# Vision transformer tower with EMA attention and expert-choice mixture of experts

A Trainium2 kernel in raw Bass, and a series of changes to it. Each change is traced through the code, then its result is given.

Five engine programs run side by side and are ordered only by semaphores wrapped in `Count`, whose `wait(eng, n)` asks for the cumulative count of events 0 to n. In the first phase `run` walks the class token and then rows of two 512-column groups through stages, while the sync engine refills the two halves of `XS` with image rows and stores `O` and `XR`. A row is traced with either integer or symbolic `i`, so looped rows share one traced body per engine. In the second phase `XS` is carved into views for the experts: tokens are picked per expert, gathered, passed through two matmuls with a Gelu, weighted by `val`, and scatter-added into the output. Most buffers with a leading index of 2 alternate by parity or by `h`.

## The inputs

The reference program's inputs, by name, type and shape:

~~~text
x: float32 [128, 3, 224, 224]
L0_tok_W: float32 [128, 2352]
L0_tok_b: float32 [128]
L0_tok_class_token: float32 [1, 128]
L0_tok_pos_embed: float32 [65, 128]
L0_attn_proj_v_w: float32 [256, 128]
L0_attn_proj_v_b: float32 [256]
L0_attn_proj_mx_w: float32 [640, 128]
L0_attn_proj_mx_b: float32 [640]
L0_attn_proj_h_w: float32 [128, 256]
L0_attn_proj_h_b: float32 [128]
L0_attn_qk_weight: float32 [2, 128]
L0_attn_qk_bias: float32 [2, 128]
L0_attn_damping_factor: float32 [128, 4, 1]
L0_attn_decay_factor: float32 [128, 4, 1]
L0_attn_ema_expansion: float32 [128, 4, 1]
L0_attn_ema_kernel_proj: float32 [128, 4]
L0_attn_ema_residual_w: float32 [128]
L0_attn_rel_pos_bias_w: float32 [1023]
L0_attn_ln_w: float32 [128]
L0_attn_ln_b: float32 [128]
L0_ffn_Wr: float32 [128, 8]
L0_ffn_W1: float32 [8, 128, 512]
L0_ffn_b1: float32 [8, 512]
L0_ffn_W2: float32 [8, 512, 128]
L0_ffn_b2: float32 [8, 128]
~~~

## The kernel

This version passes the check below. Parts that the changes do not touch are left out, as marked.

~~~python
import concourse.bass as bass
from concourse import mybir
from contextlib import ExitStack
class Count:
    def __init__(self, sem, per=1):
        self.sem = sem
        self.per = per
    def wait(self, eng, n, k=None, apart=None):
        value = n * self.per + (self.per if k is None else k)
        if isinstance(value, int) and value <= 0:
            return
        eng.wait_ge(self.sem, value)
        if apart and not isinstance(value, int):
            eng.sem_inc(apart.sem, 1)
class Group:
    def __init__(self, row, g, u, tiles, position, parity, stored):
        self.row = row
        self.g = g
        self.u = u
        self.tiles = tiles
        self.position = position
        self.parity = parity
        self.stored = stored
        self.cols = tiles * 128
def vit_tower(nc, x, tok_w, tok_b, cls_token, pos_embed, proj_v_w, proj_v_b, proj_mx_w, proj_mx_b,
# ... lines 26 to 30 left out
    ALU = mybir.AluOpType
    ACT = mybir.ActivationFunctionType
    AX = mybir.AxisListType
    ds = bass.ds
    B, C, IMG, _ = x.shape
    SEQ, D = pos_embed.shape
    NP = 8
    PATCH = IMG // NP
    V = proj_v_w.shape[0]
    VC = V // 128
    QK = qk_weight.shape[1]
    HEADS = damping.shape[1]
    MAXPOS = (rel_pos_w.shape[0] + 1) // 2
    E, _, FF = w1.shape
    FC = FF // 128
    CAP = 1024
    NTOK = B * SEQ
    EPS = 1e-5
    QSCALE = QK ** -0.5
    EMA_SCALE = HEADS ** -0.5
    ROW = D + E
    PASSES = (PATCH * C) // 4
    REST = PATCH - PASSES
    KROWS = 96 + PATCH
    HALF = B // 2
    SLAB = HALF * IMG
    NCOL = HALF * NP
    ctx = ExitStack()
    with ctx:
        def sb(name, shape, dt=F32):
            return ctx.enter_context(nc.sbuf_tensor(name, shape, dt))
        def count(name, per=1):
            return Count(ctx.enter_context(nc.semaphore(name)), per)
        XS = sb("XS", [128, 2, SLAB])
        WT = sb("WT", [128, PASSES, D])
        ident = sb("ident", [128, 128])
        VT = sb("VT", [128, 120])
# ... lines 68 to 81 left out
        LG = sb("LG", [128, E, SEQ])
        tokT = sb("tokT", [128, NP, B])
        H = sb("H", [128, 2, 4, D])
        X = sb("X", [128, 4, D])
        XT = sb("XT", [128, 2, 512])
        Vv = sb("Vv", [128, 2, 4, V])
        Y = sb("Y", [128, 2, 512])
        ET = sb("ET", [128, 2, 512])
        QKT = sb("QKT", [128, 512])
        QT = sb("QT", [128, 512])
        GT = sb("GT", [128, 2, VC, 512])
        TH = sb("TH", [128, 2, 512])
        S = sb("S", [128, 2, 4, 128])
        PT = sb("PT", [128, 512])
        G = sb("G", [128, VC, 512])
        HR = sb("HR", [128, 512])
        OT = X[:, :, :].rearrange("p t n -> p (t n)")
        O = sb("O", [128, 2, 4, D])
        XR = sb("XR", [128, 2, 4, ROW])
# ... lines 101 to 112 left out
        WN = slab1[:, 0:C * PATCH * PATCH]
        WP = slab1[:, 2352:2352 + PASSES * 128].rearrange("p (t k) -> p t k", t=PASSES)
# ... lines 115 to 118 left out
        VN = slab1[:, at + 2 * V + 640:at + 2 * V + 640 + D]
# ... lines 120 to 124 left out
        def vcol(n):
            return VT[:, n:n + 1]
        flat = XS[:, :, :].rearrange("p a b -> p (a b)")
        spot = [0]
        def view(cols, dt=F32):
            a = spot[0]
            words = cols if dt != BF16 else (cols + 1) // 2
            spot[0] += words
            v = flat[:, a:a + words]
            return v if dt == F32 else v.bitcast(dt)
        W1s = view(2 * FF).rearrange("p (a f) -> p a f", a=2)
        W2s = view(2 * FF).rearrange("p (a c d) -> p a c d", a=2, c=FC)
        R = view(520)
        Dm = view(520)
        junk = view(520)
        EX = view(520)
        S1 = view(520)
        EQ = view(520)
        CE = view(520)
        SLR = view(520)
        SL = view(E * SEQ).rearrange("p (e s) -> p e s", e=E)
# ... lines 146 to 148 left out
        HI = view((E + 1) * SEQ + 1, BF16)[:, 0:(E + 1) * SEQ].rearrange("p (e s) -> p e s", s=SEQ)
        LO = view((E + 1) * SEQ + 1, BF16)[:, 0:(E + 1) * SEQ].rearrange("p (e s) -> p e s", s=SEQ)
# ... lines 151 to 153 left out
        io32 = view(32, BF16)
        ioP = view(66, BF16)
        iob = view(1)
        IX = view(32, I32)
        IXf = view(64)
        IDX = view(2 * 8, I32).rearrange("p (a k) -> p a k", a=2)
        IDXs = view(2 * 8, I32).rearrange("p (a k) -> p a k", a=2)
        XG = view(2 * 8 * ROW).rearrange("p (a k r) -> p a k r", a=2, k=8)
        XGT = view(2 * 512).rearrange("p (a n) -> p a n", a=2)
        HT = view(2 * FC * 512).rearrange("p (a f n) -> p a f n", a=2, f=FC)
        YT = view(2 * 512).rearrange("p (a n) -> p a n", a=2)
        OW = view(2 * 8 * D).rearrange("p (a k d) -> p a k d", a=2, k=8)
        blk = view(128)
        ones = view(128)
        low = view(128)
        sel0 = view(E)
        econst = view(8)
        vdiff = view(2 * 8).rearrange("p (a k) -> p a k", a=2)
        vexp = view(2 * 8).rearrange("p (a k) -> p a k", a=2)
        val = view(2 * 8).rearrange("p (a k) -> p a k", a=2)
        small = view(32)
        smalli = view(8, I32)
        mrow = view(128)
        MB = view(E)
        IS = view(E)
        msel = view(2 * E)
        assert spot[0] <= 2 * SLAB
        bank = [ctx.enter_context(nc.psum_tensor(f"bank{n}", [128, 512], F32)) for n in range(8)]
        TOK = [bank[0], bank[1]]
        TB0, TB1 = bank[2], bank[3]
        VB = [bank[4], bank[5]]
        DB0, DB1 = bank[6], bank[7]
        rows_d = nc.dram_tensor("token_rows", [NTOK, ROW], F32, kind="Internal").ap()
        lg_d = nc.dram_tensor("logits_scratch", [B, E, SEQ], F32, kind="Internal").ap()
        slot_d = nc.dram_tensor("slot_scratch", [E, NTOK], F32, kind="Internal").ap()
        idx_d = nc.dram_tensor("index_scratch", [E, CAP], I32, kind="Internal").ap()
# ... lines 190 to 212 left out
        pe_V, dve_V = count("pe_V", 2), count("dve_V", 2)
        act_E, dve_E, relu_E = count("act_E"), count("dve_E", 8), count("relu_E")
        pe_D, act_D, pool_D = count("pe_D", 4), count("act_D", 4), count("pool_D", 2)
        pe_S, dve_S, act_S = count("pe_S"), count("dve_S", 2), count("act_S")
# ... lines 217 to 246 left out
        kept = count("kept")
        val_d, val_p, val_r = count("val_d"), count("val_p"), count("val_r")
        pe_gt, act_gt = count("pe_gt"), count("act_gt")
        pe_hid, act_hid = count("pe_hid", FC), count("act_hid", FC)
        pe_y, dve_y = count("pe_y"), count("dve_y")
        pe_yt, dve_ow = count("pe_yt"), count("dve_ow")
        emptied = {"T": act_T, "P": act_P, "Q": act_Q, "X": act_X, "L": act_L, "R": act_R,
                   "H": act_H}
        before = {
            "T": {0: ("Q", -1), 1: ("T", -1), None: None},
            "P": {0: ("T", 1), 1: ("P", -1), None: ("T", 0)},
# ... lines 258 to 261 left out
        }
        def bank_free(eng, stage, gr):
            user = before[stage][gr.u]
            if user:
                emptied[user[0]].wait(eng, gr.g + user[1])
        CLS = Group(None, 0, None, 1, 0, 0, 0)
        def groups(i):
            return (Group(i - 1, 2 * i - 1, 0, 4, 8 * i - 7, 1, i - 1), Group(i - 1, 2 * i, 1, 4, 8 * i - 3, 0, i))
        ORDER = [("T", 0), ("T", 1), ("G", 1, 0), ("N", 0), ("N", 1), ("X", 0), ("X", 1), ("G", 1, 1), ("V", 0),
# ... lines 271 to 274 left out
        CLS_ORDER = [("T",), ("N",), ("X",), ("G", 1, 0), ("V",), ("E",), ("G", 1, 1), ("D",), ("S",), ("G", 1, 2),
                     ("Z",), ("P",), ("O",), ("K", 0), ("H",), ("L",), ("G", 0, 0), ("M",), ("Q",), ("G", 0, 1),
                     ("R",), ("G", 0, 2), ("K", 1)]
        def schedule(i, attention, tokens, more):
            keep = []
            for s, *w in CLS_ORDER if attention == "cls" else ORDER:
                if s == "K":
                    if tokens:
                        keep.append((s, (w[0], i)))
                elif s == "G":
                    if tokens if w[0] else more:
                        keep.append((s, (w[0], w[1], i if w[0] else i + 1)))
                else:
                    keep.append((s, (groups(i)[w[0]] if w else CLS,)))
            return keep
        block = ctx.enter_context(nc.Block())
        def run(eng, stages, tokens_at=None):
            def iteration(i, attention, tokens, more):
                for s, w in schedule(i, attention, tokens, more):
                    if s in stages:
                        stages[s](*w)
                    if tokens_at and tokens and s not in "KG":
                        tokens_at(s, w[0], i)
            iteration(0, "cls", True, True)
            iteration(1, "groups", True, True)
            with eng.Fori(2, NP - 1) as i:
                iteration(i, "groups", True, True)
            iteration(NP - 1, "groups", True, False)
            iteration(NP, "groups", False, False)
        @block.sync
        def _(sp):
            def load_slab(half, hy):
                for c in range(C):
                    sp.dma_start(
                        XS[32 * c:32 * c + PATCH, half, :].rearrange("p (b w) -> p b w", b=HALF),
                        x[HALF * half:HALF * half + HALF, c, ds(hy * PATCH, PATCH), :].rearrange("b p w -> p b w")
                    ).then_inc(load[half].sem, 16)
            def gap_rows(half):
                for c in range(C):
                    sp.dma_start(
                        XS[32 * c + PATCH:32 * c + 32, half, :].rearrange("p (a z) -> p a z", z=448),
                        zeros[0:4, :].unsqueeze(1).to_broadcast([4, SLAB // 448, 448])
                    ).then_inc(gaps_done.sem, 16)
# ... lines 318 to 324 left out
            def store(gr):
                dve_M.wait(sp, gr.g, 3)
                sp.dma_start(out[:, ds(gr.position, gr.tiles), :], O[:, gr.parity, 0:gr.tiles, :])\
                    .then_inc(out_stored[gr.parity].sem, 16)
                act_R.wait(sp, gr.g, apart=passed_sp)
                sp.dma_start(rows_v[:, ds(gr.position, gr.tiles), :], XR[:, gr.parity, 0:gr.tiles, :])\
                    .then_inc(row_stored[gr.parity].sem, 16)
            def iteration(i, gs, more):
                if more:
                    pe_tok[0].wait(sp, i)
                    load_slab(0, i + 1)
                for gr in gs:
                    store(gr)
                if more:
                    pe_tok[1].wait(sp, i)
                    load_slab(1, i + 1)
            iteration(0, [CLS], True)
            iteration(1, groups(1), True)
            with sp.Fori(2, NP - 1) as i:
                iteration(i, groups(i), True)
            iteration(NP - 1, groups(NP - 1), False)
            def load_experts(h, e):
                sp.dma_start(W1s[:, h, :], w1[ds(e, 1), :, :].rearrange("e d f -> d (e f)")).then_inc(w_in[h].sem, 16)
                sp.dma_start(W2s[:, h, :, :], w2[ds(e, 1), :, :].rearrange("e (c f) d -> f (e c) d", f=128))\
                    .then_inc(w_in[h].sem, 16)
            pe_tok[0].wait(sp, NP - 1)
            pe_tok[1].wait(sp, NP - 1)
            for h in range(2):
                load_experts(h, h)
            for gr in groups(NP):
                store(gr)
            act_R.wait(sp, 2 * NP)
            sp.dma_start(lg_d, LG[:, :, :]).then_inc(lg_out.sem, 16)
            lg_out.wait(sp, 0)
            for e in range(E):
                sp.dma_start(R[16 * e:16 * e + 16, :].rearrange("c (b s) -> c b s", s=SEQ),
# ... lines 361 to 365 left out
            def indices(e, h):
                dve_C.wait(sp, e)
                sp.dma_start(idx_d[ds(e, 1), :].rearrange("e (h l) -> (e h) l", l=32), IX[0:32, :])\
                    .then_inc(ix_out.sem, 16)
                ix_out.wait(sp, e, apart=passed_sp)
                kept.wait(sp, e - 2)
                sp.dma_start(IDX[:, h, :], idx_d[ds(e, 1), :].rearrange("e (q k) -> (e q) k", k=8))\
                    .then_inc(ix_in.sem, 16)
            def expert(e, h, lists, load):
                if lists:
                    indices(e + 2, h)
                if load:
                    pe_y.wait(sp, 2 * e - 1)
                    load_experts(1 - h, e + 1)
            indices(0, 0)
            indices(1, 1)
            expert(0, 0, True, False)
            expert(1, 1, True, True)
            with sp.Fori(1, E // 2 - 1) as j:
                expert(2 * j, 0, True, True)
                expert(2 * j + 1, 1, True, True)
            expert(E - 2, 0, False, True)
            out_stored[0].wait(sp, NP)
            out_stored[1].wait(sp, NP - 1)
            row_stored[0].wait(sp, NP)
            row_stored[1].wait(sp, NP - 1)
        @block.gpsimd
        def _(pool):
# ... lines 394 to 402 left out
            def rstd(done, per, mv, rs, gr):
                p, n = gr.parity, gr.tiles
                pool.tensor_scalar(rs[:, p, 0:n], mv[:, p, 0:n, 1], EPS, None, ALU.add).then_inc(done.sem, 1)
                done.wait(pool, gr.g, 1)
                pool.tensor_tensor(rs[:, p, 0:n], rs[:, p, 0:n], neghalf[:, 0:n], ALU.pow).then_inc(done.sem, 1)
            def stage_N(gr):
                dve_T.wait(pool, gr.g, apart=passed)
                rstd(pool_N, 2, mvA, rsA, gr)
            def stage_X(gr):
                dve_N.wait(pool, gr.g)
                h = H[:, gr.parity, 0:gr.tiles, :]
                pool.tensor_tensor(h, h, lnb[:, :].unsqueeze(1).to_broadcast([128, gr.tiles, D]), ALU.add)\
                    .then_inc(pool_B.sem, 1)
# ... lines 416 to 423 left out
            def stage_H(gr):
                n = gr.cols
                act_H.wait(pool, gr.g)
                pool.tensor_tensor(HR[:, 0:n], HR[:, 0:n], XT[:, gr.parity, 0:n], ALU.subtract)\
                    .then_inc(pool_H.sem, 1)
            def stage_L(gr):
                dve_L.wait(pool, gr.g, apart=passed)
                rstd(pool_L, 2, mvB, rsB, gr)
            def stage_M(gr):
                dve_M.wait(pool, gr.g, apart=passed)
                rstd(pool_M, 2, mvC, rsC, gr)
            consts_done.wait(pool, 0)
            run(pool, {"N": stage_N, "X": stage_X, "D": stage_D, "H": stage_H, "L": stage_L, "M": stage_M})
            pe_tok[1].wait(pool, NP - 1)
            pe_tok[0].wait(pool, NP - 1)
            pool.memset(blk, 1.0)
            pool.memset(ones, 1.0)
            pool.memset(sel0, 0.0)
            pool.memset(econst, 2.718281828459045)
            pool.iota(io32, pattern=[[1, 32]], base=0, channel_multiplier=0, allow_small_or_imprecise_dtypes=True)
            pool.iota(ioP[:, 0:SEQ], pattern=[[1, SEQ]], base=0, channel_multiplier=0,
# ... lines 445 to 455 left out
            pool.affine_select(out=low, in_=blk, compare_op=ALU.is_gt, fill=0.0, base=0,
                               pattern=[[1, 128]], channel_multiplier=-1)
            pool.affine_select(out=sel0, in_=sel0, compare_op=ALU.not_equal, fill=1.0, base=0,
                               pattern=[[-16, E]], channel_multiplier=1).then_inc(ffn_consts.sem, 1)
            def positions(e):
                oh_l.wait(pool, e)
                pe_C.wait(pool, e - 1)
                pool.tensor_tensor(OHn[:, :, 1, :], OHl, ioP[:, 0:SEQ].unsqueeze(2).to_broadcast([128, SEQ, 32]),
                                   ALU.mult).then_inc(oh_p.sem, 1)
            def gather(e, h):
                ix_in.wait(pool, e, apart=passed)
                for k in range(8):
                    pool.indirect_dma_start(out=XG[:, h, k, :], out_offset=None, in_=rows_d,
                                            in_offset=bass.IndirectOffsetOnAxis(ap=IDX[:, h, k:k + 1], axis=0))\
                        .then_inc(gathered[h].sem, 16)
            def weights(e, h):
                val_d.wait(pool, e)
                pool.tensor_tensor(vexp[:, h, :], econst, vdiff[:, h, :], ALU.pow).then_inc(val_p.sem, 1)
            def keep(e, h):
                pool.tensor_copy(IDXs[:, h, :], IDX[:, h, :]).then_inc(kept.sem, 1)
                kept.wait(pool, e, apart=passed)
            def scatter(e, h):
                for k in range(8):
                    if k % 4 == 0:
                        dve_ow.wait(pool, 2 * e + k // 4, apart=passed)
                    pool.indirect_dma_start(out=out_flat, in_=OW[:, h, k, :], in_offset=None,
                                            out_offset=bass.IndirectOffsetOnAxis(ap=IDXs[:, h, k:k + 1], axis=0),
                                            compute_op=ALU.add).then_inc(scattered.sem, 16)
            def expert(e, h, before, lists, hots, last=False):
                if before:
                    scattered.wait(pool, e - 2, apart=passed)
                keep(e, h)
                if before:
                    scatter(e - 1, 1 - h)
                if not last:
                    weights(e + 1, 1 - h)
                if lists:
                    pe_gt.wait(pool, 2 * e + 1, apart=passed)
                    gather(e + 2, h)
                if hots:
                    positions(e + 3)
            positions(0)
            positions(1)
            row_stored[0].wait(pool, NP)
            row_stored[1].wait(pool, NP - 1)
            out_stored[0].wait(pool, NP)
            out_stored[1].wait(pool, NP - 1)
            gather(0, 0)
            gather(1, 1)
            weights(0, 0)
            positions(2)
            expert(0, 0, False, True, True)
            expert(1, 1, True, True, True)
            with pool.Fori(1, E // 2 - 1) as j:
                expert(2 * j, 0, True, True, True)
                expert(2 * j + 1, 1, True, True, True)
            expert(E - 2, 0, True, False, False)
            expert(E - 1, 1, True, False, False, last=True)
            scattered.wait(pool, E - 2)
            scatter(E - 1, 1)
            scattered.wait(pool, E - 1)
        @block.scalar
        def _(act):
            vectors = [(tok_b, R_TOKB, 1), (proj_v_b, R_BV, VC), (proj_mx_b, R_BMX, 5), (proj_h_b, R_BH, 1),
                       (qk_weight, R_QKW, 2), (qk_bias, R_QKB, 2), (ema_residual, R_OMEGA, 1),
                       (b1, R_B1, E * FC), (b2, R_B2, E), (pos_embed, R_POS, SEQ), (cls_token, R_CLS, 1)]
            for v, row, n in vectors:
                src = v.rearrange("(a n) -> a n", n=128) if len(v.shape) == 1 else \
                    v.rearrange("a (k n) -> (a k) n", n=128)
                act.dma_start(VN[row:row + n, :], src).then_inc(v_loaded.sem, 16)
            act.dma_start(WvN, proj_v_w.rearrange("(k p) d -> p k d", p=128)).then_inc(m_loaded.sem, 16)
            act.dma_start(WmN, proj_mx_w.rearrange("(k p) d -> p k d", p=128)).then_inc(m_loaded.sem, 16)
            act.dma_start(WhN, proj_h_w).then_inc(m_loaded.sem, 16)
            for n, v in enumerate((damping, decay, ema_expansion)):
                act.dma_start(ema_in[:, n, :], v.rearrange("d h o -> d (h o)")).then_inc(c_loaded.sem, 16)
# ... lines 531 to 557 left out
            def copy(dst, src, done):
                act.activation(dst, src, ACT.Copy).then_inc(done.sem, 1)
            def tiles(t, gr):
                return t[:, gr.parity, 0:gr.tiles, :]
            def ps3(b, gr):
                return b[:, 0:gr.cols].rearrange("p (t n) -> p t n", n=128)
            def stage_T(gr):
                pe_T.wait(act, gr.g)
                pool_B.wait(act, gr.g - 2)
                dve_M.wait(act, gr.g - 2)
                copy(tiles(H, gr), ps3(TB0, gr), act_T)
            def stage_X(gr):
                pe_X.wait(act, gr.g)
                dve_H.wait(act, gr.g - 2)
                copy(XT[:, gr.parity, 0:gr.cols], TB1[:, 0:gr.cols], act_X)
            def stage_E(gr):
                n, p = gr.cols, gr.parity
                act_X.wait(act, gr.g)
                pe_H.wait(act, gr.g - 2)
                act.activation(ET[:, p, 0:n], XT[:, p, 0:n], ACT.Copy, scale=vcol(R_OMEGA)).then_inc(act_E.sem, 1)
                dve_E.wait(act, gr.g)
                act.activation(ET[:, p, 0:n], ET[:, p, 0:n], ACT.Relu).then_inc(relu_E.sem, 1)
            def stage_D(gr):
# ... lines 581 to 601 left out
            def stage_P(gr):
                pe_P.wait(act, gr.g)
                pe_O.wait(act, gr.g - 1)
                copy(PT[:, 0:gr.cols], TB0[:, 0:gr.cols], act_P)
            def stage_H(gr):
                n = gr.cols
                pe_H.wait(act, gr.g)
                dve_H.wait(act, gr.g - 1)
                act.activation(HR[:, 0:n], DB1[:, 0:n], ACT.Relu, bias=derived[:, 2:3]).then_inc(act_H.sem, 1)
            def stage_L(gr):
                pe_L.wait(act, gr.g)
                out_stored[gr.parity].wait(act, gr.stored - 1)
                dve_Q.wait(act, gr.g - 2)
                copy(tiles(O, gr), ps3(TB1, gr), act_L)
            def stage_Q(gr):
                pe_Q.wait(act, gr.g)
                pe_R.wait(act, gr.g - 1)
                copy(X2T[:, 0:gr.tiles, :], ps3(TB0, gr), act_Q)
            def stage_R(gr):
                p, n = gr.parity, gr.tiles
                pe_R.wait(act, gr.g, apart=passed)
                lg = TB1[:, 0:n * E].rearrange("p (t e) -> p t e", e=E)
                copy(XR[:, p, 0:n, D:ROW], lg, act_R)
                copy(LG[:, :, ds(gr.position, n)].rearrange("p e t -> p t e"), lg, act_R)
            def stage_G(slab, c, hy):
                load[slab].wait(act, hy)
                dst = XS[96:KROWS, slab, :].rearrange("p (n q) -> p n q", q=PATCH)
                src = XS[32 * c:32 * c + PATCH, slab, :].rearrange("p (n q) -> p n q", q=PATCH)
                copy(dst[:, :, REST * c:REST * c + REST], src[:, :, PASSES:PATCH], pack[slab])
# ... lines 631 to 636 left out
            def one_hot_images(e):
                oh_l.wait(act, e)
                pe_C.wait(act, e - 1)
                act.activation(OHn[:, :, 0, :], OHl, ACT.Copy, scale=iob).then_inc(oh_b.sem, 1)
            def transposed(n, h):
                pe_gt.wait(act, n)
                pe_hid.wait(act, n - 2)
                copy(XGT[:, h, :], bank[1][:, :], act_gt)
            def hidden(n, h, e):
                for f in range(FC):
                    pe_hid.wait(act, n, f + 1)
                    pe_y.wait(act, n - 2, apart=passed)
                    act.activation(HT[:, h, f, :], bank[3 + f][:, :], ACT.Gelu,
                                   bias=VT[:, ds(R_B1 + FC * e + f, 1)]).then_inc(act_hid.sem, 1)
            def expert(e, hots, last):
                hidden(2 * e, 0, e)
                transposed(2 * e + 1, 1)
                if hots:
                    one_hot_images(e + 3)
                hidden(2 * e + 1, 1, e)
                if not last:
                    transposed(2 * e + 2, 0)
            one_hot_images(0)
            one_hot_images(1)
            one_hot_images(2)
            transposed(0, 0)
            expert(0, True, False)
            expert(1, True, False)
            with act.Fori(1, E // 2 - 1) as j:
                expert(2 * j, True, False)
                expert(2 * j + 1, True, False)
            expert(E - 2, False, False)
            expert(E - 1, False, True)
        @block.vector
        def _(dve):
            steps = [0]
            def chain(ins):
                steps[0] += 1
                ins.then_inc(dve_pro.sem, 1)
                dve_pro.wait(dve, steps[0] - 1)
# ... lines 677 to 704 left out
            def normalise(dst, src, mv, rs, gr):
                for t in range(gr.tiles):
                    last = dve.tensor_scalar(dst(t), src(t), mv[:, gr.parity, t, 0:1], rs[:, gr.parity, t:t + 1],
                                             ALU.subtract, ALU.mult)
                return last
# ... lines 710 to 723 left out
            def stage_K(half, hy):
                pe_tok[half].wait(dve, hy)
                pe_T.wait(dve, 2 * hy)
                dve.scalar_tensor_tensor(
                    out=tokT[:, :, HALF * half:HALF * half + HALF].rearrange("p w b -> p b w"),
                    in0=TOK[half][:, :].rearrange("p (b w) -> p b w", w=NP), scalar=vcol(R_TOKB),
                    in1=VT[:, ds(R_POS + 1 + hy * NP, NP)].unsqueeze(1).to_broadcast([128, HALF, NP]),
                    op0=ALU.add, op1=ALU.mult).then_inc(dve_K[half].sem, 1)
            def stage_T(gr):
                act_T.wait(dve, gr.g)
                statistics("T", lambda t: H[:, gr.parity, t, :], mvA, dve_T, gr, 1)
            def stage_N(gr):
                pool_N.wait(dve, gr.g)
                pe_X.wait(dve, gr.g - 1)
                pe_R.wait(dve, gr.g - 1 if gr.u != 1 else gr.g - 2)
                normalise(lambda t: X[:, t, :], lambda t: H[:, gr.parity, t, :], mvA, rsA, gr)\
                    .then_inc(dve_N.sem, 1)
# ... lines 741 to 745 left out
                        c = slice(128 * k, 128 * k + 128)
                        ins = dve.tensor_tensor(Vv[:, gr.parity, 0, c], VB[k][:, 0:128], nbv[:, c], ALU.max)
                    else:
                        ins = dve.tensor_tensor(Vv[:, gr.parity, 2 * k:2 * k + 2, :],
                                                VB[k][:, :].rearrange("p (t v) -> p t v", v=V),
                                                nbv[:, :].unsqueeze(1).to_broadcast([128, 2, V]), ALU.max)
                    ins.then_inc(dve_V.sem, 1)
            def stage_E(gr):
                n, p = gr.cols, gr.parity
                act_X.wait(dve, gr.g)
                def scan(h):
                    dve.tensor_tensor_scan(Y[:, h % 2, 0:n], qdec[:, h, 0:n], XT[:, p, 0:n], 0.0, ALU.mult, ALU.add)\
                        .then_inc(dve_E.sem, 1)
                def add(h, done):
                    dve_E.wait(dve, gr.g, done)
                    dve.scalar_tensor_tensor(out=ET[:, p, 0:n], in0=Y[:, h % 2, 0:n], scalar=ema_c[:, h:h + 1],
                                             in1=ET[:, p, 0:n], op0=ALU.mult, op1=ALU.add).then_inc(dve_E.sem, 1)
                dve_E.wait(dve, gr.g - 1)
                scan(0)
                scan(1)
                act_E.wait(dve, gr.g)
                add(0, 1)
                add(1, 3)
                scan(2)
                dve_E.wait(dve, gr.g, 4)
                scan(3)
                add(2, 5)
                add(3, 7)
            def stage_S(gr):
                p, n = gr.parity, gr.tiles
                pe_S.wait(dve, gr.g)
                pe_P.wait(dve, gr.g - 2)
                dve.tensor_tensor(S[:, p, 0:n, :], DB0[:, 0:gr.cols].rearrange("p (t m) -> p t m", m=128),
                                  relb[:, :].unsqueeze(1).to_broadcast([128, n, 128]), ALU.add)\
                    .then_inc(dve_S.sem, 1)
# ... lines 781 to 811 left out
            def stage_L(gr):
                act_L.wait(dve, gr.g)
                pool_L.wait(dve, gr.g - 2)
                statistics("L", lambda t: O[:, gr.parity, t, :], mvB, dve_L, gr, 1)
# ... lines 816 to 828 left out
            def stage_Q(gr):
                p = gr.parity
                pool_M.wait(dve, gr.g)
                row_stored[p].wait(dve, gr.stored - 1)
                normalise(lambda t: XR[:, p, t, 0:D], lambda t: O[:, p, t, :], mvC, rsC, gr)\
                    .then_inc(dve_Q.sem, 1)
# ... lines 835 to 837 left out
            def link(ins, wait=True):
                fsteps[0] += 1
                ins.then_inc(dve_f.sem, 1)
                if wait:
                    dve_f.wait(dve, fsteps[0] - 1)
# ... lines 843 to 855 left out
            link(dve.memset(bit, 1 << 30))
            with dve.Fori(0, 31) as it:
                dve.tensor_tensor(cand, thr, bit, ALU.bitwise_or).then_inc(step_done.sem, 1)
                step_done.wait(dve, it, 1)
# ... lines 860 to 888 left out
            dve.tensor_copy(MB, bank[0][:, 16:16 + E])
            link(dve.tensor_copy(IS, bank[0][:, 16 + E:16 + 2 * E]))
            sl_in.wait(dve, 0)
            link(dve.tensor_copy(SLi, SL.rearrange("p e s -> p (e s)")))
# ... lines 893 to 898 left out
            hilo.wait(dve, 0)
            def one_hots(e):
                oh_b.wait(dve, e - 1)
                oh_p.wait(dve, e - 1)
                i32 = io32.unsqueeze(1).to_broadcast([128, SEQ, 32])
                dve.tensor_tensor(OHl, LO[:, ds(e, 1), :].rearrange("p o s -> p (o s)").unsqueeze(2)
                                  .to_broadcast([128, SEQ, 32]), i32, ALU.is_equal).then_inc(oh_l.sem, 1)
                pe_C.wait(dve, e - 1)
                dve.tensor_tensor(OHh, HI[:, ds(e, 1), :].rearrange("p o s -> p (o s)").unsqueeze(2)
                                  .to_broadcast([128, SEQ, 32]), i32, ALU.is_equal).then_inc(oh_h.sem, 1)
            def token_index(e):
                pe_C.wait(dve, e)
                ix_out.wait(dve, e - 1)
                dve.tensor_copy(IXf[0:32, :], bank[0][0:32, 0:64]).then_inc(dve_C.sem, 1)
                dve_C.wait(dve, e, 1)
                dve.scalar_tensor_tensor(out=IX[0:32, :], in0=IXf[0:32, 0:32], scalar=float(SEQ),
                                         in1=IXf[0:32, 32:64], op0=ALU.mult, op1=ALU.add).then_inc(dve_C.sem, 1)
            def differences(e, h, j):
                gathered[h].wait(dve, j)
                dve.tensor_scalar(vdiff[:, h, :], XG[:, h, :, ds(D + e, 1)].rearrange("p k o -> p (k o)"),
                                  MB[:, ds(e, 1)], None, ALU.subtract).then_inc(val_d.sem, 1)
            def probabilities(e, h):
                val_p.wait(dve, e)
                dve_ow.wait(dve, 2 * e - 3)
                dve.tensor_scalar(val[:, h, :], vexp[:, h, :], IS[:, ds(e, 1)], None, ALU.mult)\
                    .then_inc(val_r.sem, 1)
            def result(n, h, e):
                pe_y.wait(dve, n)
                pe_yt.wait(dve, n - 2)
                dve.tensor_scalar(YT[:, h, :], bank[7][:, :], VT[:, ds(R_B2 + e, 1)], None, ALU.add)\
                    .then_inc(dve_y.sem, 1)
            def weigh(n, half, h, e):
                pe_yt.wait(dve, n)
                if half == 0:
                    scattered.wait(dve, e - 2)
                    val_r.wait(dve, e)
                dve.tensor_tensor(OW[:, h, 4 * half:4 * half + 4, :],
                                  bank[2][:, :].rearrange("p (k d) -> p k d", d=D),
                                  val[:, h, 4 * half:4 * half + 4].unsqueeze(2).to_broadcast([128, 4, D]),
                                  ALU.mult).then_inc(dve_ow.sem, 1)
            def expert(e, h, j, before, lists, hots, last=False):
                if before:
                    weigh(2 * e - 2, 0, 1 - h, e - 1)
                    result(2 * e - 1, 1, e - 1)
                if lists:
                    token_index(e + 2)
                if hots:
                    one_hots(e + 3)
                if not last:
                    differences(e + 1, 1 - h, j + h)
                if before:
                    weigh(2 * e - 1, 1, 1 - h, e - 1)
                result(2 * e, 0, e)
                if not last:
                    probabilities(e + 1, 1 - h)
            for e in (0, 1):
                one_hots(e)
                token_index(e)
            one_hots(2)
            differences(0, 0, 0)
            probabilities(0, 0)
            expert(0, 0, 0, False, True, True)
            expert(1, 1, 0, True, True, True)
            with dve.Fori(1, E // 2 - 1) as j:
                expert(2 * j, 0, j, True, True, True)
                expert(2 * j + 1, 1, j, True, True, True)
            expert(E - 2, 0, E // 2 - 1, True, False, False)
            expert(E - 1, 1, E // 2 - 1, True, False, False, last=True)
            weigh(2 * E - 2, 0, 1, E - 1)
            result(2 * E - 1, 1, E - 1)
            weigh(2 * E - 1, 1, 1, E - 1)
        @block.tensor
        def _(pe):
            const_ready.wait(pe, 0)
            v_loaded.wait(pe, 0)
            m_loaded.wait(pe, 0)
            pe.transpose(bank[5][:, 0:120], VN[0:120, :], ident[0:120, 0:120])
            for k in range(VC):
                last = pe.transpose(bank[5][:, 128 + 128 * k:256 + 128 * k], WvN[:, k, :], ident[:, :])
            last.then_inc(pe_pro.sem, 1)
            for k in range(4):
                last = pe.transpose(bank[6][:, 128 * k:128 * k + 128], WmN[:, k, :], ident[:, :])
            last.then_inc(pe_pro.sem, 1)
            pe.transpose(bank[7][:, 0:128], WmN[:, 4, :], ident[:, :])
            for k in range(VC):
# ... lines 984 to 1007 left out
            PASSES_AFTER = {("T", 0): 1, ("T", 1): 3, ("X", 0): 1, ("X", 1): 1, ("V", 0): 2, ("V", 1): 4,
# ... lines 1009 to 1015 left out
            def tokens_after(s, w, i):
                n = PASSES_AFTER.get((s, w.u), 0)
                for _ in range(n):
                    token_pass(place[0], i)
                    place[0] = (place[0] + 1) % (2 * PASSES)
            def tile(t, gr, n):
                return t[:, 128 * n:128 * n + 128]
            def stage_T(gr):
                bank_free(pe, "T", gr)
                if gr.u is not None:
                    for half in range(2):
                        dve_K[half].wait(pe, gr.row)
# ... lines 1028 to 1030 left out
            def stage_X(gr):
                dve_N.wait(pe, gr.g)
                bank_free(pe, "X", gr)
                for t in range(gr.tiles):
                    last = pe.transpose(tile(TB1, gr, t), X[:, t, :], ident[:, :])
                last.then_inc(pe_X.sem, 1)
# ... lines 1037 to 1068 left out
            def stage_S(gr):
                pool_D.wait(pe, gr.g)
                act_D.wait(pe, gr.g, 3)
                for t in range(gr.tiles):
                    last = pe.matmul(tile(DB0, gr, t), tile(QT, gr, t), tile(QKT, gr, t), start=True, stop=True)
                last.then_inc(pe_S.sem, 1)
            def stage_P(gr):
                dve_Z.wait(pe, gr.g)
                bank_free(pe, "P", gr)
                for t in range(gr.tiles):
                    last = pe.transpose(tile(TB0, gr, t), S[:, gr.parity, t, :], ident[:, :])
                last.then_inc(pe_P.sem, 1)
# ... lines 1081 to 1093 left out
            def stage_H(gr):
                n = gr.cols
                act_D.wait(pe, gr.g + 1 if gr.u == 0 else gr.g, 4)
                if gr.u == 1:
                    act_H.wait(pe, gr.g - 1)
                pe.matmul(DB1[:, 0:n], WmT[:, 4, :], ET[:, gr.parity, 0:n], start=True, stop=False)
                for c in range(VC):
                    dve_O.wait(pe, gr.g, c + 1)
                    last = pe.matmul(DB1[:, 0:n], WhT[:, c, :], G[:, c, 0:n], start=False, stop=(c == VC - 1))
                last.then_inc(pe_H.sem, 1)
            def stage_L(gr):
                dve_H.wait(pe, gr.g)
                bank_free(pe, "L", gr)
                for t in range(gr.tiles):
                    last = pe.transpose(tile(TB1, gr, t), tile(OT, gr, t), ident[:, :])
                last.then_inc(pe_L.sem, 1)
            def stage_Q(gr):
                dve_Q.wait(pe, gr.g)
                bank_free(pe, "Q", gr)
                for t in range(gr.tiles):
                    last = pe.transpose(tile(TB0, gr, t), XR[:, gr.parity, t, 0:D], ident[:, :])
                last.then_inc(pe_Q.sem, 1)
# ... lines 1116 to 1126 left out
            pe.matmul(bank[0][:, 128:129], junk[0:1, 0:128], ones[0:1, 0:1], start=True, stop=True)\
                .then_inc(pe_f.sem, 1)
            with pe.Fori(0, 31) as it:
                cnt_ready.wait(pe, it)
                pe.matmul(bank[0][:, 0:1], blk, small[:, 3:4], start=True, stop=True).then_inc(cnt_summed.sem, 1)
# ... lines 1132 to 1149 left out
            def rows_in(n, half, h, j):
                gathered[h].wait(pe, j)
                act_gt.wait(pe, n - 1)
                for k in range(4):
                    last = pe.transpose(bank[1][:, 128 * k:128 * k + 128], XG[:, h, 4 * half + k, 0:D], ident[:, :])
                last.then_inc(pe_gt.sem, 1)
            def hidden(n, half, h, j):
# ... lines 1157 to 1162 left out
            def result(n, half, h):
                dve_y.wait(pe, n - 1)
                for f in range(FC):
                    act_hid.wait(pe, n, f + 1)
                    last = pe.matmul(bank[7][:, :], W2s[:, h, f, :], HT[:, half, f, :], start=(f == 0),
                                     stop=(f == FC - 1))
                last.then_inc(pe_y.sem, 1)
            def rows_out(n, half):
                dve_y.wait(pe, n)
                dve_ow.wait(pe, n - 1)
                for k in range(4):
                    last = pe.transpose(bank[2][:, 128 * k:128 * k + 128], YT[:, half, 128 * k:128 * k + 128],
                                        ident[:, :])
                last.then_inc(pe_yt.sem, 1)
            def expert(e, h, j, before, lists, last):
                if lists:
                    compact(e + 2)
                hidden(2 * e, 0, h, j)
                rows_in(2 * e + 1, 1, h, j)
                if before:
                    rows_out(2 * e - 2, 0)
                    result(2 * e - 1, 1, 1 - h)
                hidden(2 * e + 1, 1, h, j)
                if not last:
                    rows_in(2 * e + 2, 0, 1 - h, j + h)
                if before:
                    rows_out(2 * e - 1, 1)
                result(2 * e, 0, h)
            compact(0)
            compact(1)
            rows_in(0, 0, 0, 0)
            expert(0, 0, 0, False, True, False)
            expert(1, 1, 0, True, True, False)
            with pe.Fori(1, E // 2 - 1) as j:
                expert(2 * j, 0, j, True, True, False)
                expert(2 * j + 1, 1, j, True, True, False)
            expert(E - 2, 0, E // 2 - 1, True, False, False)
            expert(E - 1, 1, E // 2 - 1, True, False, True)
            rows_out(2 * E - 2, 0)
            result(2 * E - 1, 1, 1)
            rows_out(2 * E - 1, 1)
_INS = ['x', 'L0_tok_W', 'L0_tok_b', 'L0_tok_class_token', 'L0_tok_pos_embed', 'L0_attn_proj_v_w',
# ... lines 1205 to 1209 left out
def kernel(**inputs):
    import numpy as np
    import concourse.bacc as bacc
    from concourse.bass_utils import run_bass_kernel_spmd
    nc = bacc.Bacc("TRN2", target_bir_lowering=False, num_devices=1)
    arrays, args = {}, []
    for name in _INS:
        a = np.ascontiguousarray(inputs[name])
        arrays[f"in_{name}"] = a
        args.append(nc.dram_tensor(f"in_{name}", a.shape, mybir.dt.from_np(a.dtype), kind="ExternalInput").ap())
    shape = (inputs['x'].shape[0],) + tuple(inputs['L0_tok_pos_embed'].shape)
    out = nc.dram_tensor("out_0", shape, mybir.dt.float32, kind="ExternalOutput").ap()
# ... lines 1222 to 1225 left out
~~~

## The check

Each version is built for the chip and then run in the instruction-level simulator with its race detector on. The run must end, and the outputs must be finite and agree with the reference within bounds. A version can fail by a data race (a PSUM bank conflict among them), a semaphore race, a deadlock, NaN or inf, wrong values, a read of memory that it has not written, or a refusal by the build. The simulator fills memory that was never written with NaN and refuses most reads of bytes that still belong to an earlier tile.

## Change 1, to the kernel above

~~~diff
--- before.py
+++ after.py
@@ -296,8 +296,7 @@
                     if tokens_at and tokens and s not in "KG":
                         tokens_at(s, w[0], i)
             iteration(0, "cls", True, True)
-            iteration(1, "groups", True, True)
-            with eng.Fori(2, NP - 1) as i:
+            with eng.Fori(1, NP - 1) as i:
                 iteration(i, "groups", True, True)
             iteration(NP - 1, "groups", True, False)
             iteration(NP, "groups", False, False)
~~~

The change removes the peeled iteration 1 from `run`, so that `eng.Fori` covers rows 1 to NP - 2 on each engine that calls it. Two things are to be checked: whether every wait in the stages that looks back a group or row, such as `pe_P.wait(dve, gr.g - 2)`, has a valid value at i = 1, and whether `place[0]` in `tokens_after` is the same at the start of every looped row.

`groups(1)` gives `g` = 1 and `g` = 2, so a look-back of two groups reaches n = -1. `Count.wait` computes `n * self.per + self.per`, which is 0 there for any `per`. As an integer it returned early; as a symbolic value it issues a `wait_ge` of 0, which every semaphore meets. `pe_P.wait(dve, gr.g - 2)` is 0 at g = 1 and one event, the class token's, at g = 2. `out_stored[gr.parity].wait(act, gr.stored - 1)` is 0 for `stored` = 0. `tiles`, `parity` and `u` remain Python constants, so each branch is the one the peeled row took. The waits hold.

`tokens_after` adds `PASSES_AFTER.get((s, w.u), 0)` for each stage, so every row with the `"groups"` schedule and tokens adds one fixed total to `place[0]`. The kernel above traces one body for rows 2 to 6, which serves five rows only if that total is a multiple of `2 * PASSES`. Row 1 has the same schedule and flags, so it also begins and ends at the same place. The traced body therefore fits rows 1 to 6.

Verdict: it passes the check.

Result: the version passed the check.

## Change 2, to the kernel above

~~~diff
--- before.py
+++ after.py
@@ -339,8 +339,7 @@
                     pe_tok[1].wait(sp, i)
                     load_slab(1, i + 1)
             iteration(0, [CLS], True)
-            iteration(1, groups(1), True)
-            with sp.Fori(2, NP - 1) as i:
+            with sp.Fori(1, NP - 1) as i:
                 iteration(i, groups(i), True)
             iteration(NP - 1, groups(NP - 1), False)
             def load_experts(h, e):
~~~

The change folds the sync engine's peeled row 1 into its `sp.Fori`, while the loop in `run` still starts at 2. Two things are to be checked: whether the `dve_M` and `act_R` waits in `store` have the right values for both groups at i = 1, and whether `load_slab` at i = 1 overwrites `XS` only after the reads that `pe_tok` counts for that row.

`groups(i)` at i = 1 is g = 1, parity 1, position 1, and g = 2, parity 0, position 5. `dve_M.wait(sp, gr.g, 3)` then asks for `per + 3` and `2 * per + 3`, and `act_R.wait(sp, gr.g, apart=passed_sp)` for `2 * per` and `3 * per`, the same numbers the integers gave. All are positive, so the early return in `Count.wait` played no part. The symbolic form adds a `sem_inc` on `passed_sp` after the wait; the DMA is still issued behind that wait. Stores number CLS, six trips, row 7 and row 8: nine on parity 0 and eight on parity 1, matching the closing `out_stored` waits of `NP` and `NP - 1`.

`pe_tok[0].wait(sp, i)` at i = 1 asks for rows 0 and 1 before `load_slab(0, i + 1)` refills half 0 with row 2, and `pe_tok[1]` guards half 1 likewise. The other engines still peel row 1. The Trainium skill's architecture page gives each engine its own instruction stream, and the counts are cumulative, so a peeled row and a looped row signal alike and the bounds need not match.

Verdict: it passes the check.

Result: the version passed the check.

## Change 3, on top of change 1

~~~diff
--- before.py
+++ after.py
@@ -168,8 +168,6 @@
         low = view(128)
         sel0 = view(E)
         econst = view(8)
-        vdiff = view(2 * 8).rearrange("p (a k) -> p a k", a=2)
-        vexp = view(2 * 8).rearrange("p (a k) -> p a k", a=2)
         val = view(2 * 8).rearrange("p (a k) -> p a k", a=2)
         small = view(32)
         smalli = view(8, I32)
@@ -338,8 +336,7 @@
                     pe_tok[1].wait(sp, i)
                     load_slab(1, i + 1)
             iteration(0, [CLS], True)
-            iteration(1, groups(1), True)
-            with sp.Fori(2, NP - 1) as i:
+            with sp.Fori(1, NP - 1) as i:
                 iteration(i, groups(i), True)
             iteration(NP - 1, groups(NP - 1), False)
             def load_experts(h, e):
@@ -469,7 +466,7 @@
                         .then_inc(gathered[h].sem, 16)
             def weights(e, h):
                 val_d.wait(pool, e)
-                pool.tensor_tensor(vexp[:, h, :], econst, vdiff[:, h, :], ALU.pow).then_inc(val_p.sem, 1)
+                pool.tensor_tensor(val[:, h, :], econst, val[:, h, :], ALU.pow).then_inc(val_p.sem, 1)
             def keep(e, h):
                 pool.tensor_copy(IDXs[:, h, :], IDX[:, h, :]).then_inc(kept.sem, 1)
                 kept.wait(pool, e, apart=passed)
@@ -480,17 +477,16 @@
                     pool.indirect_dma_start(out=out_flat, in_=OW[:, h, k, :], in_offset=None,
                                             out_offset=bass.IndirectOffsetOnAxis(ap=IDXs[:, h, k:k + 1], axis=0),
                                             compute_op=ALU.add).then_inc(scattered.sem, 16)
-            def expert(e, h, before, lists, hots, last=False):
+            def expert(e, h, before, lists, hots):
                 if before:
                     scattered.wait(pool, e - 2, apart=passed)
                 keep(e, h)
                 if before:
                     scatter(e - 1, 1 - h)
-                if not last:
-                    weights(e + 1, 1 - h)
                 if lists:
                     pe_gt.wait(pool, 2 * e + 1, apart=passed)
                     gather(e + 2, h)
+                    weights(e + 2, h)
                 if hots:
                     positions(e + 3)
             positions(0)
@@ -500,8 +496,9 @@
             out_stored[0].wait(pool, NP)
             out_stored[1].wait(pool, NP - 1)
             gather(0, 0)
+            weights(0, 0)
             gather(1, 1)
-            weights(0, 0)
+            weights(1, 1)
             positions(2)
             expert(0, 0, False, True, True)
             expert(1, 1, True, True, True)
@@ -509,7 +506,7 @@
                 expert(2 * j, 0, True, True, True)
                 expert(2 * j + 1, 1, True, True, True)
             expert(E - 2, 0, True, False, False)
-            expert(E - 1, 1, True, False, False, last=True)
+            expert(E - 1, 1, True, False, False)
             scattered.wait(pool, E - 2)
             scatter(E - 1, 1)
             scattered.wait(pool, E - 1)
@@ -759,7 +756,6 @@
                     dve_E.wait(dve, gr.g, done)
                     dve.scalar_tensor_tensor(out=ET[:, p, 0:n], in0=Y[:, h % 2, 0:n], scalar=ema_c[:, h:h + 1],
                                              in1=ET[:, p, 0:n], op0=ALU.mult, op1=ALU.add).then_inc(dve_E.sem, 1)
-                dve_E.wait(dve, gr.g - 1)
                 scan(0)
                 scan(1)
                 act_E.wait(dve, gr.g)
@@ -912,14 +908,12 @@
                 dve_C.wait(dve, e, 1)
                 dve.scalar_tensor_tensor(out=IX[0:32, :], in0=IXf[0:32, 0:32], scalar=float(SEQ),
                                          in1=IXf[0:32, 32:64], op0=ALU.mult, op1=ALU.add).then_inc(dve_C.sem, 1)
-            def differences(e, h, j):
+            def probabilities(e, h, j):
                 gathered[h].wait(dve, j)
-                dve.tensor_scalar(vdiff[:, h, :], XG[:, h, :, ds(D + e, 1)].rearrange("p k o -> p (k o)"),
+                dve.tensor_scalar(val[:, h, :], XG[:, h, :, ds(D + e, 1)].rearrange("p k o -> p (k o)"),
                                   MB[:, ds(e, 1)], None, ALU.subtract).then_inc(val_d.sem, 1)
-            def probabilities(e, h):
                 val_p.wait(dve, e)
-                dve_ow.wait(dve, 2 * e - 3)
-                dve.tensor_scalar(val[:, h, :], vexp[:, h, :], IS[:, ds(e, 1)], None, ALU.mult)\
+                dve.tensor_scalar(val[:, h, :], val[:, h, :], IS[:, ds(e, 1)], None, ALU.mult)\
                     .then_inc(val_r.sem, 1)
             def result(n, h, e):
                 pe_y.wait(dve, n)
@@ -930,12 +924,11 @@
                 pe_yt.wait(dve, n)
                 if half == 0:
                     scattered.wait(dve, e - 2)
-                    val_r.wait(dve, e)
                 dve.tensor_tensor(OW[:, h, 4 * half:4 * half + 4, :],
                                   bank[2][:, :].rearrange("p (k d) -> p k d", d=D),
                                   val[:, h, 4 * half:4 * half + 4].unsqueeze(2).to_broadcast([128, 4, D]),
                                   ALU.mult).then_inc(dve_ow.sem, 1)
-            def expert(e, h, j, before, lists, hots, last=False):
+            def expert(e, h, j, before, lists, hots):
                 if before:
                     weigh(2 * e - 2, 0, 1 - h, e - 1)
                     result(2 * e - 1, 1, e - 1)
@@ -943,26 +936,24 @@
                     token_index(e + 2)
                 if hots:
                     one_hots(e + 3)
-                if not last:
-                    differences(e + 1, 1 - h, j + h)
                 if before:
                     weigh(2 * e - 1, 1, 1 - h, e - 1)
                 result(2 * e, 0, e)
-                if not last:
-                    probabilities(e + 1, 1 - h)
+                if lists:
+                    probabilities(e + 2, h, j + 1)
             for e in (0, 1):
                 one_hots(e)
                 token_index(e)
             one_hots(2)
-            differences(0, 0, 0)
-            probabilities(0, 0)
+            for e in (0, 1):
+                probabilities(e, e, 0)
             expert(0, 0, 0, False, True, True)
             expert(1, 1, 0, True, True, True)
             with dve.Fori(1, E // 2 - 1) as j:
                 expert(2 * j, 0, j, True, True, True)
                 expert(2 * j + 1, 1, j, True, True, True)
             expert(E - 2, 0, E // 2 - 1, True, False, False)
-            expert(E - 1, 1, E // 2 - 1, True, False, False, last=True)
+            expert(E - 1, 1, E // 2 - 1, True, False, False)
             weigh(2 * E - 2, 0, 1, E - 1)
             result(2 * E - 1, 1, E - 1)
             weigh(2 * E - 1, 1, 1, E - 1)
~~~

The change computes probabilities in place in `val` two experts ahead without `vdiff`, `vexp` and two waits, starts the sync loop at row 1, and removes the `dve_E` wait opening `stage_E`. Two things are to be checked: whether `val[:, h, :]` keeps expert e's probabilities until both its `weigh` calls have read them, and whether `scan` overwrites `Y` only after the previous group's `add` calls have read it.

`probabilities(e + 2, h, j + 1)` closes `expert(e)` and rewrites `val[:, h, :]`, while both `weigh` calls for e run in `expert(e + 1)` and read that same half. Expert e's weights are lost, and the first `weigh` also reads `val` with no wait on the write just issued. This fault lies in the expert phase, which begins only after the stages of `run`.

`stage_E` increments `dve_E` eight times per group: scans 0 and 1, adds 0 and 1, scans 2 and 3, adds 2 and 3. `add(3, 7)` waits for seven, so `add(2, 5)` has finished reading `Y[:, 0, 0:n]` by then. `add(3, 7)` itself reads `Y[:, 1, 0:n]` and is the eighth. The deleted `dve_E.wait(dve, gr.g - 1)` asked for `8 * g`, covering that eighth event. Going from g = 1 to g = 2, the wait left in `stage_E` before `scan(1)` is `act_X.wait(dve, gr.g)`, about a copy that `ORDER` places ahead of stage V. `scan(1)` writes `Y[:, 1, 0:n]` unordered against `add(3, 7)`: a race on `Y`, met in the tower, before any expert.

Verdict: it fails with a data race.

Result: the version failed with a data race.

~~~text
RaceCondition: Single-core race (core 0)
WRITE(Y) without proper synchronization with prior op READ(Y) which is DVE instruction #90, but this WRITE is only synchronized with DVE instructions through #89.
Prior Instruction I-2017 : DVE TensorScalarPtr wait:S[dve_E]>=R[DVE_tmp_2014] out=[dt.float32@ET_set+512:[[1024, 128], [1, 512]]] in=[dt.float32@Y_set+512:[[1024, 128], [1, 512]], dt.float32@ema_c_set+3:[[4, 128], [1, 1]], dt.float32@ET_set+512:[[1024, 128], [1, 512]]] op0=AluOpType.mult reverse0=False op1=AluOpType.add reverse1=False apply_transpose=False is_tensor_scalar_addr=False is_scalar_tensor_tensor=True is_tensor_tensor_scan=False negate_second_output=False  update:S[dve_E]++1
[cut]
~~~
